# A change to a kernel

A Trainium2 kernel in raw Bass. Each change is traced through the code before it is run; then its result is given, and at the end why.

## The inputs

From the reference program:

~~~python
kernel_name = 'mk_cond_resid_d1_seqx_r2_6b83ad'
~~~

The reference program's inputs, by name, type and shape:

~~~text
x: float32 [16, 512, 512]
itok_BxS_0_999: int32 [16, 512]
itok_BxS_0_4: int32 [16, 512]
cond_512: float32 [16, 256]
cond_64: float32 [16, 64]
fside_Bx32_0: float32 [16, 32]
mask_BxS_ik0: int32 [16, 512]
L0_cond_pw_g: float32 [500, 512]
L0_cond_pw_b: float32 [500, 512]
L0_cond_cp_g: float32 [5, 512]
L0_cond_cp_b: float32 [5, 512]
L0_cond_tm_g: float32 [5, 512]
L0_cond_tm_b: float32 [5, 512]
L0_cond_ms_g: float32 [3, 512]
L0_cond_ms_b: float32 [3, 512]
L0_cond_mem_W1: float32 [256, 512]
L0_cond_mem_b1: float32 [512]
L0_cond_mem_W2: float32 [512, 512]
L0_cond_mem_b2: float32 [512]
L0_cond_mem_g: float32 [512]
L0_cond_mem_be: float32 [512]
L0_cond_noi_W1: float32 [64, 512]
L0_cond_noi_b1: float32 [512]
L0_cond_noi_W2: float32 [512, 512]
L0_cond_noi_b2: float32 [512]
L0_cond_noi_g: float32 [512]
L0_cond_noi_be: float32 [512]
L0_cond_res_W1: float32 [32, 512]
L0_cond_res_b1: float32 [512]
L0_cond_res_W2: float32 [512, 512]
L0_cond_res_b2: float32 [512]
L0_cond_res_g: float32 [512]
L0_cond_res_be: float32 [512]
L0_cond_int_W1: float32 [3072, 512]
L0_cond_int_b1: float32 [512]
L0_cond_int_W2: float32 [512, 512]
L0_cond_int_b2: float32 [512]
L0_cond_int_g: float32 [512]
L0_cond_int_be: float32 [512]
L0_cond_aw: float32 [6]
~~~

## The kernel

This version passes the check below. Parts that the changes do not touch are left out, as marked.

~~~python
from contextlib import ExitStack
import numpy as np
import concourse.bass as bass
from concourse import mybir
from concourse.alu_op_type import AluOpType as ALU
BATCHES, TOKENS, D = 16, 512, 512
P = 128
TT = TOKENS // P
FT = D // P
KT = 4 * FT
AHEAD = 3
RING = 4
STAGE = 6
EPS = 1e-5
NETS = 3
CLS_HI, CLS_LO, SCL_HI, SCL_LO = 0, 32, 64, 96
ORDER = [("x", f) for f in range(FT)]
for _f in range(FT):
# ... lines 19 to 26 stand in the diff
PREP2_AT = {9: (0, 1), 10: (2, 3)}
CLASS_SUM_AT = {2: (0,), 3: (1,), 4: (5,), 5: (6, 7, 8), 6: (9, 10, 11)}
HIDDEN_AT, CLASS_TURN_AT, CLASS_AT = 4, 7, 9
NETS_AT, NETS_TURN_AT, TURN_AT, BIAS_AT = (6, 7, 8), 9, 11, (13, 14, 15)
# ... lines 31 to 40 stand in the diff
    x_v = x.rearrange("b (p t) d -> b p t d", t=TT)
    out_v = out.rearrange("b (p t) d -> b p t d", t=TT)
    stats_dram = nc.dram_tensor("token_stats", (P, 2 * TT), f32, kind="Internal").ap()
    with ExitStack() as ctx:
        def sb(name, shape, dt=f32):
            return ctx.enter_context(nc.sbuf_tensor(name, shape, dt))
        def sem(name):
            return ctx.enter_context(nc.semaphore(name))
        x_sb = sb("x_sb", [P, TT, D])
        y_sb = sb("y_sb", [P, TT, D])
        pw_rows = sb("pw_rows", [P, TT, 2 * D])
        xbe = sb("xbe", [P, 2, TT, D])
        xhatT = sb("xhatT", [P, FT, TOKENS])
        stats_bc = sb("stats_bc", [P, P, 2, TT])
        v_sb = sb("v_sb", [P, 2, TOKENS])
        cat_hi = sb("cat_hi", [P, RING, TOKENS], f32r)
        cat_lo = sb("cat_lo", [P, RING, TOKENS], f32r)
        z_sb = sb("z_sb", [P, FT, TOKENS])
        with ExitStack() as prologue:
            def scratch(name, shape):
                return prologue.enter_context(nc.sbuf_tensor(name, shape, f32))
            net_rows = scratch("net_rows", [NB, 3, D])
            net_h = scratch("net_h", [NB, D])
# ... lines 64 to 70 stand in the diff
        w1_hi = sb("w1_hi", [P, KT, D], f32r)
# ... lines 72 to 78 stand in the diff
        o_sb = sb("o_sb", [P, D])
        rows_bc = sb("rows_bc", [P, 3, D])
# ... lines 81 to 88 stand in the diff
        xst = sb("xst", [P, TT, 6])
        xmv = sb("xmv", [P, TT, 2])
        xve = sb("xve", [P, TT])
        x_pack = sb("x_pack", [P, 2, TT])
        xrs = x_pack[:, 1, :]
        yst = sb("yst", [P, TT, 6])
        ymv = sb("ymv", [P, TT, 2])
        yve = sb("yve", [P, TT])
        yrs = sb("yrs", [P, TT])
        fst = sb("fst", [P, TT, 6])
        fmv = sb("fmv", [P, TT, 2])
        fve = sb("fve", [P, TT])
        frs = sb("frs", [P, TT])
        nst = sb("nst", [P, 6])
        nmv = sb("nmv", [P, 2])
        nrs = sb("nrs", [P, 2])
        def part(name, *dims):
            at, n = small_at[name]
            v = small_sb[:, at:at + n]
            return v.rearrange("p (a b) -> p a b", b=dims[0]) if dims else v
        w_mix, ident, cls_val = part("aw"), part("identity"), part("class_of")
# ... lines 110 to 123 stand in the diff
        dve_used = sem("dve_used")
        act_began = sem("act_began")
        act_used = sem("act_used")
        w_hi_done = sem("w_hi_done")
        w_lo_done = sem("w_lo_done")
        sum_lo_done = sem("sum_lo_done")
        mix_max = sem("mix_max")
        mix_exp = sem("mix_exp")
        mix_ready = sem("mix_ready")
        tables_ready = sem("tables_ready")
# ... lines 134 to 142 left out
        cols_ready = sem("cols_ready")
        class_turned = sem("class_turned")
        tab_hi_done = sem("tab_hi_done")
        net_turned = sem("net_turned")
        mT_ready = sem("mT_ready")
        batch_bias_ready = sem("batch_bias_ready")
        class_bias_ready = sem("class_bias_ready")
        dve_chain = sem("dve_chain")
        half_ready = sem("half_ready")
        table_in = sem("table_in")
# ... lines 153 to 159 stand in the diff
        xve_done = sem("xve_done")
        xrs_done = sem("xrs_done")
        x_packed = sem("x_packed")
        stats_in = sem("stats_in")
        x_kept = sem("x_kept")
        centred = sem("centred")
        xhat_done = sem("xhat_done")
        ymul = sem("ymul")
        yadd = sem("yadd")
        ystat = sem("ystat")
# ... lines 170 to 175 stand in the diff
        fve_done = sem("fve_done")
        frs_done = sem("frs_done")
        o_done = sem("o_done")
        fnum = sem("fnum")
        out_ready = sem("out_ready")
        xbe_done = sem("xbe_done")
        tr_ready = sem("tr_ready")
        t_copied = sem("t_copied")
        x_hi_done = sem("x_hi_done")
        x_lo_done = sem("x_lo_done")
        picked = sem("picked")
        v_done = sem("v_done")
        m_hi_done = sem("m_hi_done")
        m_lo_done = sem("m_lo_done")
        first_done = sem("first_done")
        z_done = sem("z_done")
        hid_hi_done = sem("hid_hi_done")
        hid_lo_done = sem("hid_lo_done")
        second_done = sem("second_done")
# ... lines 195 to 202 stand in the diff
        tiles = []
        def add(tensor, row, rows=P):
            tiles.append((tensor[row:row + rows, :], rows))
            return len(tiles) - 1
        SOURCE = {"h": 0, "t": 1, "s": 5}
        for k in range(FT):
            for j in (2, 3, 4):
                add(int_W1, j * D + k * P)
        MOD = []
        NET = []
        for i, (kind, f) in enumerate(ORDER[FT:]):
            if i == 6:
                NET += [add(W1s[0], c * P) for c in range(2)]
                NET += [add(W1s[n], 0, W1s[n].shape[0]) for n in (1, 2)]
            MOD.append(add(int_W1, SOURCE[kind] * D + f * P))
        NETW2 = len(tiles)
        for n in range(NETS):
            for k in range(FT):
                add(W2s[n], k * P)
        W2_0 = len(tiles)
        for k in range(FT):
            add(int_W2, k * P)
        BIAS0 = len(tiles)
        for k in range(FT):
            for j in (2, 3, 4):
                add(int_W1, j * D + k * P)
        PE_TILES = [n for n in range(NETS * FT, len(tiles)) if not W2_0 <= n < BIAS0]
        ACT_TILES = MOD + list(range(W2_0, BIAS0))
        def used(order, n):
            return order.index(n) + 1
# ... lines 233 to 245 left out
        def _(sp):
            def load_x(b):
                wait(sp, tr_ready, TRS * (b - 1) + FT)
                wait(sp, ymul, TT * b)
                wait(sp, xbe_done, TT * b)
                sp.dma_start(x_sb[:, :, :], x_v[b]).then_inc(x_in, 16)
            def load_ids(b):
                wait(sp, onehot_ready, b)
                for half in range(2):
                    sp.dma_start(ids_sb[64 * half:64 * half + 64, :],
                                 ids[half, b].partition_broadcast(64)).then_inc(ids_in, 16)
            def store(b, par):
                sp.wait_ge(out_ready, TT * (b + 1))
                sp.dma_start(out_v[b], xbe[:, par]).then_inc(stored[par], 16)
            sp.dma_start(small_sb[:, :], small).then_inc(small_in, 16)
            for n, (src, rows_in_tile) in enumerate(tiles):
                if n == NETS:
                    sp.dma_start(x_sb[:, :, :], x_v[0]).then_inc(x_in, 16)
# ... lines 264 to 270 stand in the diff
                    sp.dma_start(net_rows[:, :, :], net_vecs).then_inc(net_rows_in, 16)
                if n == NETW2 + 6:
                    load_x(1)
                    load_ids(1)
                if n >= STAGE:
                    released(sp, n - STAGE)
                sp.dma_start(stage[n % STAGE][0:rows_in_tile, :], src).then_inc(stage_in[n % STAGE], 16)
            def chunk(b, par, first=False, last=False):
                if not (first or last):
                    load_x(b + 1)
                    load_ids(b + 1)
                if not first:
                    store(b - 1, 1 - par)
            chunk(0, 0, first=True)
            with sp.Fori(0, BATCHES // 2 - 1) as pair:
# ... lines 286 to 288 left out
            chunk(BATCHES - 1, 1, last=True)
            for t in range(TT):
                sp.wait_ge(out_ready, TT * (BATCHES - 1) + t + 1)
                sp.dma_start(out_v[BATCHES - 1, :, t, :], xbe[:, 1, t, :]).then_inc(last_stored, 16)
            sp.wait_ge(last_stored, 16 * TT)
            for par in range(2):
                sp.wait_ge(stored[par], 16 * (BATCHES // 2 - par))
        @block.gpsimd
        def _(pool):
# ... lines 298 to 302 left out
            def x_rstd(b):
                pool.wait_ge(xaggr, TT * (b + 1))
                pool.nop(nofuse=True)
# ... lines 306 to 308 left out
                pool.nop(nofuse=True)
                pool.dma_start(stats_dram, x_pack[:, :, :].rearrange("p s t -> p (s t)")).then_inc(x_packed, 16)
            def x_spread(b):
                wait(pool, xhat_done, FT * b)
                pool.wait_ge(x_packed, 16 * (b + 1))
                pool.nop(nofuse=True)
                pool.dma_start(stats_bc[:, :, :, :].rearrange("q p s t -> q (p s t)"),
                               stats_dram.rearrange("p c -> (p c)").partition_broadcast(P)).then_inc(stats_in, 16)
            def add_be(b, par):
                wait(pool, stored[par], 8 * (b - par))
# ... lines 319 to 335 stand in the diff
                    return
                pool.wait_ge(m_hi_done, n + 1)
                pool.tensor_tensor(cat_lo[:, kk % RING, :], v_sb[:, MOD_BEFORE[kk] % 2, :],
                                   cat_hi[:, kk % RING, :].bitcast(f32), ALU.subtract).then_inc(m_lo_done, 1)
            def hidden_low(b, h):
                pool.wait_ge(hid_hi_done, FT * b + h + 1)
                pool.tensor_tensor(hid_lo[:, h, :], z_sb[:, h, :], hid_hi[:, h, :].bitcast(f32),
                                   ALU.subtract).then_inc(hid_lo_done, 1)
            pool.memset(minus_half[:, :], -0.5).then_inc(half_ready, 1)
            pool.memset(eps_col[:, :], EPS).then_inc(half_ready, 1)
            pool.wait_ge(half_ready, 2)
            pool.memset(nrs[:, :], 0.0).then_inc(hid_lo_done, FT)
            pool.memset(class_cols[:, :, :], 0.0).then_inc(cols_cleared, 1)
            def sum_low(i):
                pool.wait_ge(w_hi_done, i + 1)
                pool.tensor_tensor(w1_lo[:, i, :], z_sb[:, i % 2, :], w1_hi[:, i, :].bitcast(f32),
                                   ALU.subtract).then_inc(sum_lo_done, 1)
            for i in range(FT - 1):
                sum_low(i)
            x_rstd(0)
            sum_low(FT - 1)
# ... lines 357 to 370 stand in the diff
                low_part(0, kk)
            def net_rstd():
                pool.wait_ge(net_stats, 1)
                pool.tensor_tensor(nrs[0:NB, 0:1], nmv[0:NB, 1:2], eps_col[0:NB, 0:1], ALU.add).then_inc(net_ve, 1)
                pool.wait_ge(net_ve, 1)
                pool.tensor_tensor(nrs[0:NB, 1:2], nrs[0:NB, 0:1], minus_half[0:NB, 0:1], ALU.pow).then_inc(net_rs, 1)
            def chunk(b, par, first=False, last=False):
                for k in range(KT):
                    kk = k + AHEAD
                    if first and kk < FT + AHEAD:
                        continue
                    if first and k == NETS_TURN_AT + 1:
                        net_rstd()
                    if kk < KT:
                        low_part(b, kk)
                    elif not last:
                        low_part(b + 1, kk - KT)
# ... lines 388 to 393 stand in the diff
                    if not first and k in (4, 6, 8, 10):
                        t = (k - 4) // 2
                        rstd(faggr, TT * (b - 1) + t + 1, fve, fve_done, frs, frs_done, fmv, slice(t, t + 1),
# ... lines 397 to 405 stand in the diff
                            x_spread(b + 1)
                        if k == (15 if first else 14):
                            if first:
                                pool.wait_ge(act_used, MODS + FT)
                                pool.wait_ge(pe_used, len(PE_TILES))
                            add_be(b + 1, 1 - par)
                    if first and k == FT:
                        pool.wait_ge(rows_bc_in, 16)
                        add_be(0, 0)
            chunk(0, 0, first=True)
            with pool.Fori(0, BATCHES // 2 - 1) as pair:
# ... lines 417 to 419 left out
            chunk(BATCHES - 1, 1, last=True)
            tail = BATCHES - 1
# ... lines 422 to 425 left out
        def _(act):
# ... lines 427 to 429 left out
            def begin_sum(i):
                n = NETS * i
                stage_wait(act, n)
                wait(act, sum_lo_done, i - 1)
                act.activation(z_sb[:, i % 2, :], stage[n % STAGE], ACT.Copy, scale=w_mix[:, 2:3]).then_inc(act_began, 1)
            def prepare(i, dst, n, scale):
                slot = z_sb[:, i % 2, :]
                if n is None:
                    act.wait_ge(dve_used, (NETS - 1) * (i + 1))
                else:
# ... lines 440 to 444 left out
                    act.activation(slot, stage[n % STAGE], ACT.Copy, scale=scale).then_inc(act_used, 1)
                    act.wait_ge(act_used, i - FT + 1)
                act.activation(dst, slot, ACT.Copy).then_inc(w_hi_done, 1)
            def prepare_w1(i):
                if i < FT:
                    prepare(i, w1_hi[:, i, :], None, None)
                else:
                    j = SOURCE[ORDER[i][0]]
                    prepare(i, w1_hi[:, i, :], MOD[i - FT], w_mix[:, j:j + 1])
            def prepare_w2(k):
                prepare(KT + k, w2_hi[:, k, :], W2_0 + k, 1.0)
            def nets_silu():
                act.wait_ge(pe_used, used(PE_TILES, NET[-1]))
                for i in range(NETS * FT):
                    act.activation(net_hidT[:, i, :], o_ps[:, 0, i * BATCHES:(i + 1) * BATCHES],
                                   ACT.Silu, bias=b1_cols[:, i:i + 1]).then_inc(net_silu, 1)
            def nets_copy():
                act.wait_ge(pe_used, used(PE_TILES, NETW2 + NETS * FT - 1))
                act.activation(net_outT[:, :, :].rearrange("p k b -> p (k b)"), o_ps[:, 0, 0:FT * NB],
                               ACT.Copy).then_inc(net_copied, 1)
            def make(b, kk):
                kind, f = ORDER[kk]
                if kind == "x":
# ... lines 468 to 485 stand in the diff
                act.wait_ge(hid_lo_done, FT * b + h + 1)
                act.activation(z_sb[:, h, :], hid_ps[:, h, :], ACT.Silu,
                               bias=batch_bias[:, h, bass.ds(b, 1)]).then_inc(z_done, 1)
            def hidden_high(b, h):
                act.wait_ge(z_done, FT * b + h + 1)
                act.wait_ge(second_done, TT * (b + 1))
                act.activation(hid_hi[:, h, :], z_sb[:, h, :], ACT.Copy).then_inc(hid_hi_done, 1)
            begin_sum(0)
            prepare_w1(0)
            begin_sum(1)
            make(0, 0)
            for kk in range(1, FT):
                if kk + 1 < FT:
                    begin_sum(kk + 1)
                else:
                    act.wait_ge(table_in, 16)
                    act.activation(class_tab[:, :, :], tab_raw, ACT.Copy).then_inc(tab_hi_done, 1)
# ... lines 503 to 507 left out
            def chunk(b, first=False, last=False):
                for k in range(KT):
                    if first:
# ... lines 511 to 520 left out
                    if not first and k == 0:
# ... lines 522 to 524 left out
                    if kk < KT:
                        make(b, kk)
                    elif not last:
                        make(b + 1, kk - KT)
                    if not first and k < 2:
                        hidden_high(b - 1, 2 * k)
                        hidden_high(b - 1, 2 * k + 1)
            chunk(0, first=True)
            act.wait_ge(batch_bias_ready, FT)
            with act.Fori(0, BATCHES // 2 - 1) as pair:
# ... lines 535 to 537 left out
            chunk(BATCHES - 1, last=True)
            for h in range(FT):
                hidden(BATCHES - 1, h, tail=True)
        @block.vector
        def _(dve):
            def x_stats(b, t):
# ... lines 544 to 547 left out
                dve.nop(nofuse=True)
                dve.bn_aggr(xmv[:, t, :], xst[:, t, :]).then_inc(xaggr, 1)
            def x_norm(b, f):
                dve.wait_ge(x_kept, FT * b + f + 1)
                dve.wait_ge(stats_in, 16 * (b + 1))
                mean, deviation = [stats_bc[:, :, i, :].rearrange("q p t -> q t p") for i in range(2)]
                v = xhatT[:, f, :].rearrange("q (t p) -> q t p", t=TT)
                dve.tensor_tensor(v, v, mean, ALU.subtract).then_inc(centred, 1)
                dve.wait_ge(centred, FT * b + f + 1)
                dve.tensor_tensor(v, v, deviation, ALU.mult).then_inc(xhat_done, 1)
            def y_mul(b, t):
                dve.wait_ge(rows_in[t], 16 * (b + 1))
# ... lines 560 to 566 stand in the diff
                n = TT * b + t + 1
                dve.wait_ge(ymul, n)
                dve.scalar_tensor_tensor(y_sb[:, t, :], y_sb[:, t, :], xrs[:, t:t + 1], pw_rows[:, t, D:2 * D],
                                         ALU.mult, ALU.add).then_inc(yadd, 1)
                dve.wait_ge(yadd, n)
                dve.bn_stats(yst[:, t, :], y_sb[:, t, :]).then_inc(ystat, 1)
                dve.wait_ge(ystat, n)
# ... lines 574 to 588 stand in the diff
                    dve.tensor_tensor(cat_lo[:, kk % RING, :], xhatT[:, f, :], cat_hi[:, kk % RING, :].bitcast(f32),
# ... lines 590 to 603 stand in the diff
                wait(dve, out_ready, n - 1)
                dve.tensor_tensor(o_sb[:, :], o_ps[:, t % 2, :], b2_bc, ALU.add).then_inc(o_done, 1)
                dve.wait_ge(o_done, n + 1)
                dve.bn_stats(fst[:, t, :], o_sb[:, :]).then_inc(fstat, 1)
                dve.wait_ge(fstat, n)
                dve.nop(nofuse=True)
                dve.bn_aggr(fmv[:, t, :], fst[:, t, :]).then_inc(faggr, 1)
                dve.wait_ge(faggr, n)
                dve.scalar_tensor_tensor(o_sb[:, :], o_sb[:, :], fmv[:, t, 0:1], g_bc,
                                         ALU.subtract, ALU.mult).then_inc(fnum, 1)
            def out_sum(b, t, par):
# ... lines 615 to 618 left out
                dve.scalar_tensor_tensor(xbe[:, par, t, :], o_sb[:, :], frs[:, t:t + 1], xbe[:, par, t, :],
                                         ALU.mult, ALU.add).then_inc(out_ready, 1)
            def hidden_parts(b, h):
                dve.wait_ge(z_done, FT * b + h + 1)
                dve.wait_ge(second_done, TT * (b + 1))
                dve.tensor_copy(hid_hi[:, h, :], z_sb[:, h, :]).then_inc(hid_hi_done, 1)
                dve.wait_ge(hid_hi_done, FT * b + h + 1)
                dve.tensor_tensor(hid_lo[:, h, :], z_sb[:, h, :], hid_hi[:, h, :].bitcast(f32),
                                  ALU.subtract).then_inc(last_lo_done, 1)
# ... lines 628 to 631 left out
            def sum_blocks(i):
                v = z_sb[:, i % 2, :]
                dve.wait_ge(act_began, i + 1)
                for j in (1, 2):
                    n = NETS * i + j
                    stage_wait(dve, n)
                    dve.scalar_tensor_tensor(v, stage[n % STAGE], w_mix[:, 2 + j:3 + j], v,
                                             ALU.mult, ALU.add).then_inc(dve_used, 1)
                    dve.wait_ge(dve_used, (NETS - 1) * i + j)
            def prepare(i, dst_hi, dst_lo):
                v = z_sb[:, i % 2, :]
                dve.wait_ge(w_hi_done, i + 1)
                dve.tensor_tensor(dst_lo, v, dst_hi.bitcast(f32), ALU.subtract).then_inc(w_lo_done, 1)
            def prepare_w1(i):
                prepare(i, w1_hi[:, i, :], w1_lo[:, i, :])
            def prepare_w2(k):
                prepare(KT + k, w2_hi[:, k, :], w2_lo[:, k, :])
            def class_pad():
# ... lines 650 to 652 left out
                for at, n_cls, bases in PAD_COLS:
                    for base in bases:
                        dve.tensor_copy(class_cols[:, :, base:base + n_cls], sums[:, :, at:at + n_cls]).then_inc(cols_ready, 1)
            def class_rows():
                dve.wait_ge(class_turned, 1)
                link(dve.tensor_copy(class_bias[:, :], o_ps[:, 1, :]))
                for base in (CLS_LO, SCL_LO):
                    rows = slice(base, base + 32)
                    dve.tensor_tensor(class_bias[rows, :], o_ps[rows, 1, :], class_bias[rows, :].bitcast(f32),
                                      ALU.subtract).then_inc(class_bias_ready, 1)
# ... lines 663 to 668 left out
            def nets_norm():
                dve.wait_ge(net_rs, 1)
                link(dve.tensor_scalar(net_h[:, :], net_h[:, :], nmv[0:NB, 0:1], nrs[0:NB, 1:2],
                                       ALU.subtract, ALU.mult))
                link(dve.tensor_tensor(net_h[:, :], net_h[:, :], net_rows[:, 1, :], ALU.mult))
                dve.tensor_tensor(net_h[:, :], net_h[:, :], net_rows[:, 2, :], ALU.add).then_inc(m_rows, 1)
            def nets_weigh():
                dve.wait_ge(net_turned, 1)
                turned = o_ps[:, 0, 0:FT * NB].rearrange("p (k q) -> p k q", q=NB)
                for n in range(NETS):
                    cols = slice(BATCHES * n, BATCHES * (n + 1))
                    dve.tensor_scalar(mT[:, :, cols], turned[:, :, cols], w_mix[:, 2 + n:3 + n], None,
                                      ALU.mult).then_inc(mT_ready, 1)
            def add_b1():
                dve.wait_ge(pe_used, len(PE_TILES))
                for h in range(FT):
                    dve.tensor_scalar(batch_bias[:, h, :], o_ps[:, 1, h * BATCHES:(h + 1) * BATCHES],
# ... lines 686 to 689 left out
            dve.tensor_scalar(w_tmp[:, 0:1], w_tmp[:, 1:2], -1.0, None, ALU.mult).then_inc(mix_max, 1)
# ... lines 691 to 693 left out
            dve.tensor_scalar(w_mix, w_mix, w_tmp[:, 3:4], None, ALU.mult).then_inc(mix_ready, 1)
            dve.wait_ge(mix_ready, 1)
            for i, j in enumerate((1, 5, 0)):
                dve.tensor_scalar(shifts[:, FT * i:FT * (i + 1), :], shifts[:, FT * i:FT * (i + 1), :],
                                  w_mix[:, j:j + 1], None, ALU.mult).then_inc(shifts_ready, 1)
# ... lines 699 to 706 left out
            for kk in range(FT, FT + AHEAD):
                if ORDER[kk][0] == "t":
                    x_norm(0, ORDER[kk][1])
                make(0, kk)
                prepare_w1(kk)
            def chunk(b, par, first=False, last=False):
                for k in range(KT):
                    kk = k + AHEAD
                    if first:
# ... lines 716 to 724 left out
                            class_rows()
                        if k == NETS_TURN_AT + 1:
                            nets_stats()
                        if k == TURN_AT:
                            nets_norm()
                        if k == TURN_AT + 1:
                            nets_weigh()
                    if kk < KT:
                        make(b, kk)
                    elif not last:
# ... lines 735 to 742 stand in the diff
                    if k in Y_STATS_AT[first]:
                        y_add(b, Y_STATS_AT[first].index(k))
                    if not first and k in (4, 6, 8, 10):
                        out_stats(b - 1, (k - 4) // 2)
                    if not first and k in (5, 7, 9, 11):
                        out_sum(b - 1, (k - 5) // 2, 1 - par)
                    if not last:
                        if k in (8, 9, 10, 11):
                            x_stats(b + 1, k - 8)
                        if k == 13:
                            compare(b + 1)
                if first:
                    add_b1()
            chunk(0, 0, first=True)
            with dve.Fori(0, BATCHES // 2 - 1) as pair:
# ... lines 758 to 760 left out
            chunk(BATCHES - 1, 1, last=True)
            for h in range(FT):
                hidden_parts(BATCHES - 1, h)
            for t in range(TT):
                out_stats(BATCHES - 1, t)
                out_sum(BATCHES - 1, t, 1)
        @block.tensor
        def _(pe):
# ... lines 769 to 773 left out
            def class_sum(i):
                kind, f = ORDER[FT + i]
                at, n_cls = (5, 3) if kind == "s" else (0, 5)
                pe.wait_ge(shifts_ready, 3)
                stage_wait(pe, MOD[i])
                shared_bank(lambda h: o_ps[:, 1, 8 * h + at:8 * h + at + n_cls], stage[MOD[i] % STAGE],
                            shifts[:, FT * "tsh".index(kind) + f, 0:n_cls], i == 0,
                            i == MODS - 1).then_inc(pe_used, 1)
# ... lines 782 to 786 left out
            def nets_hidden():
                for n in NET:
                    stage_wait(pe, n)
                for n in range(NETS):
                    parts = (0, 1) if n == 0 else (n + 1,)
                    for h in range(FT):
                        i = n * FT + h
                        for c in parts:
                            depth = tiles[NET[c]][1]
                            ins = pe.matmul(o_ps[:, 0, i * BATCHES:(i + 1) * BATCHES],
# ... lines 797 to 800 left out
            def nets_output(n):
                if n == 0:
                    pe.wait_ge(net_silu, NETS * FT)
                for k in range(FT):
                    i = FT * n + k
                    stage_wait(pe, NETW2 + i)
                    shared_bank(lambda h: o_ps[:, 0, NB * h + BATCHES * n:NB * h + BATCHES * (n + 1)],
# ... lines 808 to 820 left out
            def batch_sum(part):
                if part == 0:
                    pe.wait_ge(mT_ready, NETS)
                for i in range(FT * part, FT * part + FT):
                    k, j = i // NETS, i % NETS
                    stage_wait(pe, BIAS0 + i)
                    shared_bank(lambda h: o_ps[:, 1, h * BATCHES:(h + 1) * BATCHES], stage[(BIAS0 + i) % STAGE],
                                mT[:, k, BATCHES * j:BATCHES * (j + 1)], i == 0,
                                i == NETS * FT - 1).then_inc(pe_used, 1)
            def make(b, kk):
                kind, f = ORDER[kk]
                if kind in "xh":
                    if kind == "x" and f > 0:
                        pe.wait_ge(x_kept, FT * b + f)
                    elif kind == "h" and f == 0:
                        pe.wait_ge(x_kept, FT * (b + 1))
                    else:
                        wait(pe, t_copied, FT * b + f)
                    if kind == "x":
                        pe.wait_ge(x_in, 16 * (b + 1))
                    elif f == 0:
                        pe.wait_ge(yhat_done, TT * (b + 1))
                    src = x_sb if kind == "x" else y_sb
# ... lines 844 to 855 stand in the diff
                    pe.wait_ge(sum_lo_done, k + 1)
                elif bias_last:
                    pe.wait_ge(w_lo_done, k + 1 - FT)
                if k < FT:
                    pe.wait_ge(x_lo_done, FT * b + k + 1)
                else:
                    pe.wait_ge(m_lo_done, MODS * b + MOD_BEFORE[k] + 1)
            def first_part(k, h, start):
                hi, lo = cat_hi[:, k % RING, :], cat_lo[:, k % RING, :]
                cols = slice(h * P, (h + 1) * P)
# ... lines 866 to 868 left out
                pe.matmul(acc, w1_lo[:, k, cols], hi, start=False, stop=(k == KT - 1)).then_inc(first_done, 1)
            def first(b, k, bias_last=False):
                first_ready(b, k, bias_last)
                for h in range(FT):
                    if k == 0:
                        wait(pe, z_done, FT * (b - 1) + h + 1)
                    if k == (CLASS_AT if bias_last else 0):
                        pe.wait_ge(onehot_ready, b + 1)
                        pe.wait_ge(class_bias_ready, 2)
                        pe.matmul(hid_ps[:, h, :], class_bias[:, h * P:(h + 1) * P], onehot[:, :],
                                  start=(k == 0), stop=False)
                    first_part(k, h, start=(bias_last and k == 0))
            def second(b, t):
                pe.wait_ge(hid_lo_done, FT * (b + 2))
# ... lines 883 to 891 left out
            def last_tiles(b):
                for k in range(KT - RING, KT - 1):
# ... lines 894 to 896 left out
                first_ready(b, KT - 1)
                for h in (0, 1):
                    first_part(KT - 1, h, start=False)
                for h in (2, 3):
                    for k in range(KT - RING, KT):
                        first_part(k, h, start=False)
            pe.wait_ge(small_in, 16)
            pe.transpose(g_ps[:, 0:P], ident, ident).then_inc(second_done, TT)
            make(0, 0)
            make(0, 1)
            def chunk(b, first_chunk=False, last=False):
                for k in range(KT):
                    kk = k + AHEAD
                    if first_chunk:
                        if k in BIAS_AT:
                            batch_sum(BIAS_AT.index(k))
                    if first_chunk and k < FT:
                        pass
                    elif kk < KT:
                        make(b, kk)
                    elif not last:
                        make(b + 1, kk - KT)
                    if first_chunk and k == NETS_TURN_AT:
                        nets_to_rows()
                    if last and k == KT - RING:
                        last_tiles(b)
                        return
                    first(b, k, bias_last=first_chunk)
                    if first_chunk:
# ... lines 926 to 939 left out
                        if k in NETS_AT:
                            nets_output(NETS_AT.index(k))
                    if not first_chunk and k in SECOND_AT:
                        second(b - 1, SECOND_AT[k])
                if first_chunk:
                    pe.wait_ge(w_lo_done, KT)
            chunk(0, first_chunk=True)
            with pe.Fori(0, BATCHES // 2 - 1) as pair:
# ... lines 948 to 950 left out
            chunk(BATCHES - 1, last=True)
            for t in range(TT):
                pe.wait_ge(o_done, TT * (BATCHES - 1) + t)
# ... lines 954 to 957 left out
_NETS = ["mem", "noi", "res"]
def kernel(**inputs):
# ... lines 960 to 963 left out
    def put(name, a):
        a = np.ascontiguousarray(a)
        arrays[name] = a
        return nc.dram_tensor(name, a.shape, mybir.dt.from_np(a.dtype), kind="ExternalInput").ap()
    def given(name):
        return np.asarray(inputs[name])
    def cond(name):
        return given("L0_cond_" + name)
    def by_column(ids):
        return ids.reshape(BATCHES, P, TT).transpose(0, 2, 1).reshape(BATCHES, TOKENS)
    def cols(v):
        return v.reshape(FT, P).T
    def turned(tab):
        t = tab.T.reshape(FT, P, -1).transpose(1, 0, 2)
        return np.pad(t, ((0, 0), (0, 0), (0, 5 - t.shape[2]))).reshape(P, -1)
    def features_first(v):
        t = v.T
        t = np.pad(t, ((0, -len(t) % P), (0, 0)))
        return t.reshape(-1, P, BATCHES).transpose(1, 0, 2).reshape(P, -1)
    class_of = np.full((P, 1), -1.0, np.float32)
    for base, n in ((CLS_HI, 5), (CLS_LO, 5), (SCL_HI, 3), (SCL_LO, 3)):
        class_of[base:base + n, 0] = np.arange(n)
    pieces = dict(
        aw=np.broadcast_to(cond("aw"), (P, 6)),
        identity=np.eye(P, dtype=np.float32),
        class_of=class_of,
        b1T=np.concatenate([cols(cond(n + "_b1")) for n in _NETS], axis=1),
        ib1T=cols(cond("int_b1")),
        sT=np.concatenate([features_first(given(n)) for n in ("cond_512", "cond_64", "fside_Bx32_0")], axis=1),
        shifts=np.concatenate([turned(cond(n)) for n in ("tm_b", "ms_b", "cp_b")], axis=1),
    )
    small_at, at = {}, 0
# ... lines 996 to 1004 stand in the diff
    cls, scl = given("itok_BxS_0_4"), given("mask_BxS_ik0")
    pathway = given("itok_BxS_0_999")
# ... lines 1007 to 1013 stand in the diff
        net_vecs=put("net_vecs", np.repeat(net_vecs, BATCHES, axis=0)),
        pw=put("pw", np.concatenate([cond("pw_g"), cond("pw_b")], axis=1)),
        W1s=[put(n + "_W1", cond(n + "_W1")) for n in _NETS],
        W2s=[put(n + "_W2", cond(n + "_W2")) for n in _NETS],
        int_W1=put("int_W1", cond("int_W1")), int_W2=put("int_W2", cond("int_W2")),
        out=nc.dram_tensor("out", (BATCHES, TOKENS, D), mybir.dt.float32, kind="ExternalOutput").ap(),
    )
    build(nc, **args)
    r = run_bass_kernel_spmd(nc, [arrays], core_ids=[0])
    return r.results[0]["out"]
~~~

## The check

Each version is built for the chip and then run in the instruction-level simulator with its race detector on. The run must end, and the outputs must be finite and agree with the reference within bounds. A version can fail by a data race, a semaphore race, a deadlock, NaN or inf, wrong values, a read of memory that it has not written, or a refusal by the build. The simulator fills memory that was never written with NaN and refuses most reads of bytes that still belong to an earlier tile.

## Change 1, to the kernel above

~~~diff
--- before.py
+++ after.py
@@ -19,8 +19,9 @@
     ORDER += [("t", _f), ("s", _f)]
 ORDER += [("h", f) for f in range(FT)]
 MOD_BEFORE = [sum(kind != "x" for kind, _ in ORDER[:k]) for k in range(KT + 1)]
+PICK_BEFORE = [sum(kind in "ts" for kind, _ in ORDER[:k]) for k in range(KT + 1)]
 TR_BEFORE = [sum(kind in "xh" for kind, _ in ORDER[:k]) for k in range(KT + 1)]
-MODS, TRS = MOD_BEFORE[KT], TR_BEFORE[KT]
+MODS, TRS, PICKS = MOD_BEFORE[KT], TR_BEFORE[KT], PICK_BEFORE[KT]
 SECOND_AT = {3: 0, 5: 1, 7: 2, 9: 3}
 LAST_DONE = [FT * (KT - RING) + n for n in (2 * RING - 1, 2 * RING, 3 * RING, 4 * RING)]
 PREP_AT = {4: (7, 8, 9), 5: (10, 11), 6: (12, 13), 7: (14, 15)}
@@ -31,10 +32,10 @@
 X_NORM_AT = {False: (0, 2, 4, 6), True: (4, 6)}
 Y_MUL_AT = {False: (0, 1, 2, 3), True: (4, 4, 5, 5)}
 Y_STATS_AT = {False: (1, 3, 5, 7), True: (4, 5, 6, 7)}
-Y_NORM_AT = {False: (2, 4, 6, 8), True: (5, 6, 7, 8)}
+Y_NORM_AT = {False: (3, 5, 7, 8), True: (6, 7, 8, 8)}
 PAD_COLS = ((0, 5, (CLS_HI, CLS_LO)), (5, 3, (SCL_HI, SCL_LO)))
 NB = NETS * BATCHES
-def build(nc, x, ids, pid, small, small_at, scales, rows, net_vecs, pw, W1s, W2s, int_W1, int_W2, out):
+def build(nc, x, ids, pid, small, small_at, scales, rows, net_vecs, pw, cp, W1s, W2s, int_W1, int_W2, out):
     f32, f32r, i32 = mybir.dt.float32, mybir.dt.float32r, mybir.dt.int32
     ACT = mybir.ActivationFunctionType
     AX = mybir.AxisListType
@@ -64,7 +65,6 @@
             net_hidT = scratch("net_hidT", [P, NETS * FT, BATCHES])
             net_outT = scratch("net_outT", [P, FT, NB])
             mT = scratch("mT", [P, FT, NB])
-            first_yT = scratch("first_yT", [P, TOKENS])
             class_cols = scratch("class_cols", [P, FT, P])
         hid_hi = sb("hid_hi", [P, FT, TOKENS], f32r)
         hid_lo = sb("hid_lo", [P, FT, TOKENS], f32r)
@@ -72,7 +72,7 @@
         w1_lo = sb("w1_lo", [P, KT, D], f32r)
         w2_hi = sb("w2_hi", [P, FT, D], f32r)
         w2_lo = sb("w2_lo", [P, FT, D], f32r)
-        class_tab = sb("class_tab", [P, 3, D], f32r)
+        class_tab = sb("class_tab", [P, 2, D], f32r)
         class_bias = sb("class_bias", [P, D], f32r)
         onehot = sb("onehot", [P, TOKENS], f32r)
         ids_sb = sb("ids_sb", [P, TOKENS], i32)
@@ -81,8 +81,8 @@
         b2_bc, g_bc, be_bc = [rows_bc[:, i, :] for i in range(3)]
         small_sb = sb("small_sb", [P, small.shape[1]])
         batch_bias = sb("batch_bias", [P, FT, BATCHES])
-        pid_all = sb("pid_all", [P, BATCHES * TT], i32)
-        pid_now = sb("pid_now", [P, TT], i32)
+        row_ids = sb("row_ids", [P, BATCHES * 2 * TT], i32)
+        row_ids_now = sb("row_ids_now", [P, 2 * TT], i32)
         w_tmp = sb("w_tmp", [P, 4])
         minus_half = sb("minus_half", [P, TT])
         eps_col = sb("eps_col", [P, TT])
@@ -110,14 +110,14 @@
         b1_cols, ib1_cols = part("b1T"), part("ib1T")
         sT, shifts = part("sT", BATCHES), part("shifts", 5)
         stage = [xbe[:, 1, i, :] for i in range(TT)] + [z_sb[:, 2, :], z_sb[:, 3, :]]
-        tab_raw = y_sb[:, 0:3, :]
+        tab_raw = y_sb[:, 0:2, :]
         hid_ps = ctx.enter_context(nc.psum_tensor("hid_ps", [P, FT, D], f32))
         t_ps = ctx.enter_context(nc.psum_tensor("t_ps", [P, TOKENS], f32))
         g_ps = ctx.enter_context(nc.psum_tensor("g_ps", [P, TOKENS], f32))
         o_ps = ctx.enter_context(nc.psum_tensor("o_ps", [P, 2, D], f32))
         small_in = sem("small_in")
         rows_bc_in = sem("rows_bc_in")
-        pid_in = sem("pid_in")
+        row_ids_in = sem("row_ids_in")
         net_rows_in = sem("net_rows_in")
         stage_in = [sem(f"stage_in{i}") for i in range(STAGE)]
         pe_used = sem("pe_used")
@@ -153,7 +153,8 @@
         x_in = sem("x_in")
         ids_in = sem("ids_in")
         rows_in = [sem(f"rows_in{t}") for t in range(TT)]
-        pid_ready = sem("pid_ready")
+        class_rows_in = [sem(f"class_rows_in{t}") for t in range(TT)]
+        row_ids_ready = sem("row_ids_ready")
         onehot_ready = sem("onehot_ready")
         xstat = sem("xstat")
         xaggr = sem("xaggr")
@@ -170,6 +171,7 @@
         yaggr = sem("yaggr")
         yve_done = sem("yve_done")
         yrs_done = sem("yrs_done")
+        yscaled = sem("yscaled")
         yhat_done = sem("yhat_done")
         fstat = sem("fstat")
         faggr = sem("faggr")
@@ -195,8 +197,6 @@
         stored = [sem(f"stored{p}") for p in range(2)]
         last_stored = sem("last_stored")
         last_lo_done = sem("last_lo_done")
-        def yT(b):
-            return first_yT[:, :] if isinstance(b, int) and b == 0 else z_sb[:, 0, :]
         def wait(eng, s, value):
             if not isinstance(value, int) or value > 0:
                 eng.wait_ge(s, value)
@@ -264,7 +264,7 @@
                 if n == NETS * (FT - 1):
                     load_ids(0)
                     sp.dma_start(tab_raw, scales).then_inc(table_in, 16)
-                    sp.dma_start(pid_all[:, :], pid).then_inc(pid_in, 16)
+                    sp.dma_start(row_ids[:, :], pid).then_inc(row_ids_in, 16)
                 if n == NETS * FT + 2:
                     sp.dma_start(rows_bc[:, :, :], rows.partition_broadcast(P)).then_inc(rows_bc_in, 16)
                 if n == NETW2:
@@ -319,17 +319,24 @@
                 wait(pool, x_in, 16 * (b + 1))
                 for t in range(TT):
                     pool.tensor_tensor(xbe[:, par, t, :], x_sb[:, t, :], be_bc, ALU.add).then_inc(xbe_done, 1)
-            def pid_copy(b):
+            def ids_now(b):
                 for t in range(TT):
                     wait(pool, rows_in[t], 16 * b)
-                pool.tensor_copy(pid_now[:, :], pid_all[:, bass.ds(b * TT, TT)]).then_inc(pid_ready, 1)
-                pool.wait_ge(pid_ready, b + 1)
+                    wait(pool, class_rows_in[t], 16 * b)
+                pool.tensor_copy(row_ids_now[:, :], row_ids[:, bass.ds(b * 2 * TT, 2 * TT)]).then_inc(row_ids_ready, 1)
+                pool.wait_ge(row_ids_ready, b + 1)
             def gather(b, t):
-                wait(pool, yadd, TT * (b - 1) + t + 1)
+                wait(pool, yscaled, TT * (b - 1) + t + 1)
                 pool.nop(nofuse=True)
                 pool.indirect_dma_start(pw_rows[:, t, :], None, pw[:, :],
-                                        bass.IndirectOffsetOnAxis(ap=pid_now[:, t:t + 1], axis=0)
+                                        bass.IndirectOffsetOnAxis(ap=row_ids_now[:, t:t + 1], axis=0)
                                         ).then_inc(rows_in[t], 16)
+            def gather_class(b, t):
+                pool.wait_ge(ymul, TT * b + t + 1)
+                pool.nop(nofuse=True)
+                pool.indirect_dma_start(pw_rows[:, t, 0:D], None, cp[:, :],
+                                        bass.IndirectOffsetOnAxis(ap=row_ids_now[:, TT + t:TT + t + 1], axis=0)
+                                        ).then_inc(class_rows_in[t], 16)
             def low_part(b, kk):
                 n = MODS * b + MOD_BEFORE[kk]
                 if ORDER[kk][0] == "x":
@@ -357,14 +364,14 @@
             x_spread(0)
             pool.wait_ge(tab_hi_done, 1)
             pool.wait_ge(sum_lo_done, FT)
-            for i, base in enumerate((CLS_LO, SCL_LO, CLS_LO)):
+            for i, base in enumerate((CLS_LO, SCL_LO)):
                 rows = slice(base, base + 32)
                 wait(pool, tables_ready, i)
                 pool.tensor_tensor(class_tab[rows, i, :], tab_raw[rows, i, :],
                                    class_tab[rows, i, :].bitcast(f32), ALU.subtract).then_inc(tables_ready, 1)
-            pool.wait_ge(tables_ready, 3)
-            pool.wait_ge(pid_in, 16)
-            pid_copy(0)
+            pool.wait_ge(tables_ready, 2)
+            pool.wait_ge(row_ids_in, 16)
+            ids_now(0)
             for t in range(TT):
                 gather(0, t)
             for kk in range(FT, FT + AHEAD):
@@ -388,6 +395,9 @@
                     if not first and k < 2:
                         hidden_low(b - 1, 2 * k)
                         hidden_low(b - 1, 2 * k + 1)
+                    for t in range(TT):
+                        if Y_MUL_AT[first][t] == k:
+                            gather_class(b, t)
                     if k in Y_STATS_AT[first]:
                         t = Y_STATS_AT[first].index(k)
                         rstd(yaggr, TT * b + t + 1, yve, yve_done, yrs, yrs_done, ymv, slice(t, t + 1), TT * b + t + 1)
@@ -397,9 +407,9 @@
                              TT * (b - 1) + t + 1)
                     if not last:
                         if k == 8:
-                            pid_copy(b + 1)
-                        if k in (8, 9, 10, 11):
-                            gather(b + 1, k - 8)
+                            ids_now(b + 1)
+                        if k in (9, 10, 11, 12):
+                            gather(b + 1, k - 9)
                         if k == 12:
                             x_rstd(b + 1)
                         if k == 13:
@@ -468,18 +478,20 @@
                     act.wait_ge(tr_ready, TRS * b + TR_BEFORE[kk] + 1)
                     wait(act, first_done, FT * (KT * b + kk - RING + 1))
                     act.activation(cat_hi[:, kk % RING, :], t_ps[:, :], ACT.Copy).then_inc(x_hi_done, 1)
-                    wait(act, v_done, MODS * (b - 1) + 2 * FT)
+                    wait(act, v_done, PICKS * b)
                     act.activation(xhatT[:, f, :], t_ps[:, :], ACT.Copy).then_inc(x_kept, 1)
                     return
+                n = MODS * b + MOD_BEFORE[kk]
+                slot = v_sb[:, MOD_BEFORE[kk] % 2, :]
                 if kind == "h":
                     act.wait_ge(tr_ready, TRS * b + TR_BEFORE[kk] + 1)
-                    wait(act, v_done, MODS * b + MOD_BEFORE[kk])
-                    if f == 0:
-                        act.wait_ge(hid_lo_done, FT * (b + 1))
-                    act.activation(yT(b), t_ps[:, :], ACT.Copy).then_inc(t_copied, 1)
-                act.wait_ge(v_done, MODS * b + MOD_BEFORE[kk] + 1)
+                    act.wait_ge(m_lo_done, n - 1)
+                    act.activation(slot, t_ps[:, :], ACT.Copy).then_inc(t_copied, 1)
+                    act.wait_ge(t_copied, FT * b + f + 1)
+                else:
+                    act.wait_ge(v_done, PICKS * b + PICK_BEFORE[kk] + 1)
                 wait(act, first_done, FT * (KT * b + kk - RING + 1))
-                act.activation(cat_hi[:, kk % RING, :], v_sb[:, MOD_BEFORE[kk] % 2, :], ACT.Copy).then_inc(m_hi_done, 1)
+                act.activation(cat_hi[:, kk % RING, :], slot, ACT.Copy).then_inc(m_hi_done, 1)
             def hidden(b, h, tail=False):
                 done = LAST_DONE[h] if tail else FT * (KT - 1) + h + 1
                 act.wait_ge(first_done, FT * KT * b + done)
@@ -560,7 +572,7 @@
                 dve.wait_ge(xrs_done, b + 1)
                 wait(dve, tr_ready, TRS * b)
                 if isinstance(b, int) and b == 0 and t == 0:
-                    dve.wait_ge(tables_ready, 3)
+                    dve.wait_ge(tables_ready, 2)
                 dve.scalar_tensor_tensor(y_sb[:, t, :], x_sb[:, t, :], xmv[:, t, 0:1], pw_rows[:, t, 0:D],
                                          ALU.subtract, ALU.mult).then_inc(ymul, 1)
             def y_add(b, t):
@@ -574,15 +586,24 @@
                 dve.nop(nofuse=True)
                 dve.bn_aggr(ymv[:, t, :], yst[:, t, :]).then_inc(yaggr, 1)
             def y_norm(b, t):
-                dve.wait_ge(yrs_done, TT * b + t + 1)
-                dve.tensor_scalar(y_sb[:, t, :], y_sb[:, t, :], ymv[:, t, 0:1], yrs[:, t:t + 1],
-                                  ALU.subtract, ALU.mult).then_inc(yhat_done, 1)
+                n = TT * b + t + 1
+                dve.wait_ge(yaggr, n)
+                dve.wait_ge(class_rows_in[t], 16 * (b + 1))
+                dve.scalar_tensor_tensor(y_sb[:, t, :], y_sb[:, t, :], ymv[:, t, 0:1], pw_rows[:, t, 0:D],
+                                         ALU.subtract, ALU.mult).then_inc(yscaled, 1)
+                dve.wait_ge(yscaled, n)
+                dve.wait_ge(yrs_done, n)
+                dve.tensor_scalar(y_sb[:, t, :], y_sb[:, t, :], yrs[:, t:t + 1], None, ALU.mult).then_inc(yhat_done, 1)
             def compare(b):
                 dve.wait_ge(ids_in, 32 * (b + 1))
-                wait(dve, picked, MODS * b)
+                wait(dve, picked, PICKS * b)
+                if isinstance(b, int) and b == 1:
+                    dve.wait_ge(first_done, FT * (CLASS_AT + 1))
                 dve.tensor_scalar(onehot[:, :], ids_sb[:, :], cls_val[:, 0:1], None, ALU.is_equal).then_inc(onehot_ready, 1)
             def make(b, kk):
                 kind, f = ORDER[kk]
+                if kind == "h":
+                    return
                 if kind == "x":
                     dve.wait_ge(x_hi_done, FT * b + f + 1)
                     dve.wait_ge(x_kept, FT * b + f + 1)
@@ -590,14 +611,11 @@
                                       ALU.subtract).then_inc(x_lo_done, 1)
                     return
                 n = MODS * b + MOD_BEFORE[kk]
-                if kind == "h":
-                    dve.wait_ge(t_copied, FT * b + f + 1)
-                else:
-                    dve.wait_ge(xhat_done, FT * b + f + 1)
-                dve.wait_ge(picked, n + 1)
+                dve.wait_ge(xhat_done, FT * b + f + 1)
+                dve.wait_ge(picked, PICKS * b + PICK_BEFORE[kk] + 1)
                 wait(dve, m_lo_done, n - 1)
-                dve.tensor_tensor(v_sb[:, MOD_BEFORE[kk] % 2, :], g_ps[:, :],
-                                  yT(b) if kind == "h" else xhatT[:, f, :], ALU.mult).then_inc(v_done, 1)
+                dve.tensor_tensor(v_sb[:, MOD_BEFORE[kk] % 2, :], g_ps[:, :], xhatT[:, f, :],
+                                  ALU.mult).then_inc(v_done, 1)
             def out_stats(b, t):
                 n = TT * b + t + 1
                 dve.wait_ge(second_done, n + TT)
@@ -735,8 +753,9 @@
                         make(b + 1, kk - KT)
                     if k in X_NORM_AT[first]:
                         x_norm(b, X_NORM_AT[first].index(k) + (FT - len(X_NORM_AT[first])))
-                    if k in Y_NORM_AT[first]:
-                        y_norm(b, Y_NORM_AT[first].index(k))
+                    for t in range(TT):
+                        if Y_NORM_AT[first][t] == k:
+                            y_norm(b, t)
                     for t in range(TT):
                         if Y_MUL_AT[first][t] == k:
                             y_mul(b, t)
@@ -844,12 +863,12 @@
                     for t in range(TT):
                         ins = pe.transpose(t_ps[:, t * P:(t + 1) * P], src[:, t, f * P:(f + 1) * P], ident)
                     ins.then_inc(tr_ready, 1)
-                if kind != "x":
-                    wait(pe, v_done, MODS * b + MOD_BEFORE[kk])
+                if kind in "ts":
+                    wait(pe, v_done, PICKS * b + PICK_BEFORE[kk])
                     pe.wait_ge(onehot_ready, b + 1)
                     if isinstance(b, int):
-                        pe.wait_ge(tables_ready, 3)
-                    pe.matmul(g_ps[:, :], class_tab[:, "tsh".index(kind), f * P:(f + 1) * P], onehot[:, :],
+                        pe.wait_ge(tables_ready, 2)
+                    pe.matmul(g_ps[:, :], class_tab[:, "ts".index(kind), f * P:(f + 1) * P], onehot[:, :],
                               start=True, stop=True).then_inc(picked, 1)
             def first_ready(b, k, bias_last=False):
                 if bias_last and k < FT:
@@ -996,9 +1015,8 @@
     for name, piece in pieces.items():
         small_at[name] = (at, piece.shape[1])
         at += piece.shape[1]
-    scales = np.zeros((P, 3, D), np.float32)
-    for i, (name, bases) in enumerate((("tm_g", (CLS_HI, CLS_LO)), ("ms_g", (SCL_HI, SCL_LO)),
-                                       ("cp_g", (CLS_HI, CLS_LO)))):
+    scales = np.zeros((P, 2, D), np.float32)
+    for i, (name, bases) in enumerate((("tm_g", (CLS_HI, CLS_LO)), ("ms_g", (SCL_HI, SCL_LO)))):
         for base in bases:
             scales[base:base + len(cond(name)), i] = cond(name)
     net_vecs = np.stack([np.stack([cond(n + v) for v in ("_b2", "_g", "_be")]) for n in _NETS])
@@ -1007,7 +1025,9 @@
     args = dict(
         x=put("x", given("x")),
         ids=put("ids", np.stack([by_column(cls), by_column(scl)])),
-        pid=put("pid", pathway.reshape(BATCHES, P, TT).transpose(1, 0, 2).reshape(P, BATCHES * TT)),
+        pid=put("pid", np.stack([pathway.reshape(BATCHES, P, TT), cls.reshape(BATCHES, P, TT)], axis=2)
+                .transpose(1, 0, 2, 3).reshape(P, BATCHES * 2 * TT)),
+        cp=put("cp", cond("cp_g")),
         small=put("small", np.concatenate(list(pieces.values()), axis=1)), small_at=small_at,
         scales=put("scales", scales),
         rows=put("rows", np.stack([cond("int_b2"), cond("int_g"), cond("int_be")])),
~~~

### Trace

1. The diff in order.
- `PICK_BEFORE`, `PICKS` added: with ORDER as x0..x3, four (t,s) pairs, h0..h3, MODS=12, TRS=8, PICKS=8.
- `Y_NORM_AT` becomes (3,5,7,8) and (6,7,8,8); `build` takes `cp`.
- `first_yT` removed; `class_tab` and `tab_raw` go from 3 to 2 blocks.
- `pid_*` becomes `row_ids` [128,128] and `row_ids_now` [128,8]; semaphores `class_rows_in[t]` and `yscaled` added.
- Pool: `ids_now`, `gather` on `yscaled`, new `gather_class`, tables loop of 2, gathers moved to k=9..12.
- ACT: h copies `t_ps` straight into a `v_sb` slot.
- DVE: `y_norm` in two instructions, `compare` waits changed, `make` returns for h.
- PE: picks into `g_ps` only for t,s.
- Host: `scales` 2 blocks, `pid` stacked with class ids, `cp` put.

2. Are the new indices right? The stack has shape (16,128,2,4), transposed to (128,16,2,4), so `row_ids[:, 8b:8b+8]` holds four pathway ids, then four class ids. `gather_class` uses column `TT + t`. Token p*4+t matches `x_v`'s "(p t)". `ids` already loads cls into an i32 tile by a plain queue, so the dtype fits. The value is ((y-mean)*cp)*rstd, the old product with the scale taken before the transpose instead of after it.

3. Can `gather_class` overwrite live rows? It writes `pw_rows[:, t, 0:D]` after `ymul >= TT*b+t+1`, the completion of the instruction that reads those columns. `y_add` reads D:2D, disjoint bytes. `y_norm` waits `class_rows_in[t] >= 16*(b+1)`. The next `gather(b+1,t)` writes all 2D columns after `yscaled >= TT*b+t+1`; yscaled follows yaggr, which follows yadd, so both halves are free. The first batch's gather has no earlier reader. Each semaphore has one DMA in flight, which is what the Trainium skill's DMA page requires of counts of 16.

4. Could `row_ids_now` be rewritten under a gather? `ids_now(b+1)` waits `rows_in[t]` and `class_rows_in[t]` at 16*(b+1) for every t. All eight DMAs are then complete, and the copy is waited for through `row_ids_ready`.

5. Is the two-step norm ordered? Instruction one waits yaggr, so `ymv` and the bn_stats read of `y_sb` are complete. Instruction two waits `yscaled` and `yrs_done`. Both operand forms, one pointer scalar with None and a scalar_tensor_tensor all in SBUF, are already used elsewhere. `yrs` for b+1 is rewritten only after yaggr(b+1), behind y_mul(b+1) waiting `tr_ready, TRS*(b+1)`, behind PE's `yhat_done`. That chain closes.

6. Can Pool and DVE deadlock? First chunk: Pool skips k<4, and Y_MUL_AT is (4,4,5,5), so all four gathers are issued. At k=4 DVE runs y_mul 0 and 1, then y_add 0; Pool issues gathers 0 and 1, then rstd 0. The norms at 6,7,8,8 need gathers from k=4,5 and rstd from k=4..7. Middle chunk: y_mul at 0..3, gathers at Pool 0..3, stats at 1,3,5,7, norms at 3,5,7,8. At k=3 DVE's y_norm(0) precedes y_mul(3); it needs Pool's gather at k=0 and rstd at k=1, which need only DVE k<=1. Pool's gather 3 waits afterwards. Norm 3 at k=8 needs Pool k<=7. `hidden_low` at k=0,1 waits on hidden values of batch b-1, not on these norms. The last chunk has the same positions without next-batch work. No cycle appears in the printed waits.

7. Does ACT's new `m_lo_done` wait close a loop? h0 has n=8 in batch 0 and waits for 7, the low part of n=6 (kk=10), Pool k=7; ACT reaches h0 at k=9. h3 has n=11 and waits for 10, n=9 (kk=13), Pool k=10; ACT reaches it at k=12. Pool before k=10 needs DVE norms of k<=8 and PE's second tiles at k<=9, all earlier. It advances.

8. `v_sb` now has two writers. Is the slot free each way? Count n-1 means n-2, the same slot's previous value, has been read by Pool, and Pool had waited `m_hi_done`, so ACT's read is complete too. The next batch's t0 on DVE waits `m_lo_done, n-1`, with n=12 a count of 11, which covers h2. MODS is even, so the parity agrees. ACT waits its own `t_copied` before reading the slot. PE overwrites `t_ps` only after `t_copied`.

9. Does dropping `picked` for h expose `onehot`? Readers are the picks and the class-bias matmuls. For b>=1 the latter are at first(b,0), before the pick kk=11 at PE k=8, and matmuls complete in order. In batch 0 they come at k=9, after pick 11; the new `first_done, FT * (CLASS_AT + 1)` is 40, reached by the fourth h of k=9. `compare(1)` is called with an integer in chunk 0, at DVE k=13, while PE k=9 needs nothing later than DVE k=8. This is covered.

10. Picks and `xhatT`: PE waits `v_done` PICKS*b+PICK_BEFORE before writing `g_ps`; DVE waits `picked` one higher. For batch 1's t0 that is 8, then 9. ACT overwrites `xhatT` after `v_done >= 8b`, all t,s readers of the previous batch.

11. Tables: `scales` is (128,2,512), matching `tab_raw` and `class_tab`. The Pool loop raises `tables_ready` to 2, and every printed wait is 2. "ts".index selects 0 or 1. y_mul(0,0) waits 2 before overwriting `y_sb`.

12. Does removing `first_yT` alias something new? The remaining scratch is 6144+2048+768*3+2048=12544 bytes, still under the 16384 of `hid_hi` and `hid_lo`, so `w1_hi` stays clear. `class_cols` moves within `hid_lo`. PE has finished those sources before the last first_done of batch 0, which gates z_done and then the hidden writes. Dropping the `hid_lo_done` wait from h goes with dropping its write to `z_sb[:, 0, :]`. SBUF shrinks overall. Omitted lines that might use old names or counts cannot be checked.

13. Weighing: no printed fault survives. The riskiest access is the class gather into half of `pw_rows`; it is closed before by `pool.wait_ge(ymul, TT * b + t + 1)` and after by the `yscaled` wait in `gather`. The second is `onehot` in batch 0, closed by the added first_done wait. The forecast is a pass.

Verdict before the run: it passes the check (chance of passing: 89 in 100).

### Result

The version passed the check.

## Why change 1 passed

A near version failed with a data race:

~~~text
RaceCondition: Single-core race (core 0)
READ(ymv) without proper synchronization with prior op WRITE(ymv) which is DVE instruction #165, but this READ is only synchronized with DVE instructions through #164.
Prior Instruction I-2196 : DVE BNStatsAggregate out=[dt.float32@ymv_set+6:[[8, 128], [1, 2]]] in=[dt.float32@yst_set+18:[[24, 128], [1, 6]]]  update:S[yaggr]++1
[cut]
~~~

From that version to this one:

~~~diff
--- before.py
+++ after.py
@@ -588,4 +588,5 @@
             def y_norm(b, t):
                 n = TT * b + t + 1
+                dve.wait_ge(yaggr, n)
                 dve.wait_ge(class_rows_in[t], 16 * (b + 1))
                 dve.scalar_tensor_tensor(y_sb[:, t, :], y_sb[:, t, :], ymv[:, t, 0:1], pw_rows[:, t, 0:D],
~~~

The place most likely to break is `y_norm`. Its first instruction takes the mean `ymv[:, t, 0:1]` as a scalar, and DVE itself wrote that mean with `bn_aggr(ymv[:, t, :], ...)`. The old `y_norm` opened with `dve.wait_ge(yrs_done, ...)`. Pool produces that count only after waiting on `yaggr`, so the aggregate had completed.

The change moves `yrs_done` behind the first instruction. The wait left in front, `class_rows_in[t]`, follows only `ymul`, which precedes the statistics. `dve.wait_ge(yaggr, n)`, with n = TT*b+t+1, restores the order.

The near version differs in that line alone, and the message names the pair: a READ of `ymv` after BNStatsAggregate #165, ordered only through #164. Its output `ymv_set+6` and input `yst_set+18` are token tile t=3. #164 is likely the `bn_stats` awaited through `ystat`.

The rule, from the message and from the Trainium skill's VectorE page, is that issue order on DVE does not make a same-engine read-after-write safe. The page also says that one intervening DVE op removed the measured stale read. In chunk 0 `y_norm` of t=2 stands between the two, and its wait on `yscaled` already orders the t=3 read, so the reported read is likely from a later chunk. There the printed code puts `out_sum` of t=1 and the s3 multiply between the two, so a wrong value on the chip from the near version is unclear; not run.

The trace in hindsight. Step 5 decided it: "Instruction one waits yaggr, so `ymv` and the bn_stats read of `y_sb` are complete". The near run confirms that this wait is needed.

Step 11 is false where it says "every printed wait is 2": the loop's `wait(pool, tables_ready, i)` waits for 1 at i=1. Nothing changes, since the loop still ends at 2.

Step 9's "PE k=9 needs nothing later than DVE k=8" rested partly on left-out lines, because the position of `class_rows` is not printed. The pass settles for the simulator that neither this nor the unseen names and counts of step 12 broke.

Step 13 ranked the `pw_rows` gather and `onehot` as riskiest and passed over the `ymv` read that the near version broke.

To carry over. When a change splits an instruction or moves a wait behind a new first instruction, check which waits still stand before each operand's first read. A value written earlier on the same VectorE queue needs one too.
